# A change to a kernel

A Trainium2 kernel in Tile for eight cores. Each change is traced through the code before it is run; then its result is given, and at the end why.

## The inputs

From the reference program:

~~~python
kernel_name = 'mk_xattn_ffn_d1_seqx_r2_a729a8'
~~~

The reference program's inputs, by name, type and shape, before any split over the cores:

~~~text
x: bfloat16 [8, 1024, 512]
ctx_768: bfloat16 [8, 64, 384]
L0_xattn_Wq: bfloat16 [512, 512]
L0_xattn_bq: bfloat16 [512]
L0_xattn_Wk: bfloat16 [384, 512]
L0_xattn_bk: bfloat16 [512]
L0_xattn_Wv: bfloat16 [384, 512]
L0_xattn_bv: bfloat16 [512]
L0_xattn_Wo: bfloat16 [512, 512]
L0_xattn_bo: bfloat16 [512]
L0_ffn_W1: bfloat16 [512, 2048]
L0_ffn_b1: bfloat16 [2048]
L0_ffn_quantum_phases: bfloat16 [2048]
L0_ffn_quantum_weights_real: bfloat16 [2048]
L0_ffn_quantum_weights_imag: bfloat16 [2048]
L0_ffn_W2: bfloat16 [2048, 512]
L0_ffn_b2: bfloat16 [512]
~~~

## The kernel

This version passes the check below.

~~~python
import math
from contextlib import ExitStack
from concourse import mybir
from concourse.dve_ops import TENSOR_ADD_SAT
from concourse.libnrt import PhysicalAddress, get_dma_mask_from_physical, logical_to_physical_core_id
from concourse.masks import make_identity
F32, BF16, I32 = mybir.dt.float32, mybir.dt.bfloat16, mybir.dt.int32
ACT = mybir.ActivationFunctionType
ALU = mybir.AluOpType
ET = mybir.EngineType
TURN = 6.28318
A_TURN = 0.1 / (2 * math.pi)
BIG = 3.3895e38
P, D, S, NT, HD, DFF, KEYS, CC = 128, 512, 1024, 8, 32, 2048, 64, 384
COL = 0.00052
LAT_SAME, LAT_X, HOLD = 0.13, 0.18, 0.4
def input_shard_spec():
    b = ("core_a", "core_b", "hbm")
    return {"x": (b, None, None), "ctx_768": (b, None, None)}
class Buf:
    def __init__(self, make=None, tag=None):
        self.make, self.tag, self.writers, self.users, self.ap_ = make, tag, [], [], None
        self.left, self.end, self.live = 0, 0.0, False
    @property
    def ap(self):
        if self.ap_ is None:
            self.ap_ = self.make()
        return self.ap_
class Op:
    pass
class Planner:
    def __init__(self, caps):
        self.ops, self.caps = [], caps
    def op(self, eng, prio, fn, r=(), w=(), rw=(), after=(), table=None, lat=0.0):
        o = Op()
        o.eng, o.prio, o.fn, o.table, o.lat = eng, prio, fn, table, lat
        o.deps = list(after)
        for b in list(r) + list(rw):
            o.deps += b.writers
        for b in rw:
            o.deps += b.users
        o.bufs = list(dict.fromkeys(list(r) + list(w) + list(rw)))
        for b in o.bufs:
            b.users.append(o)
            b.left += 1
        for b in list(w) + list(rw):
            b.writers.append(o)
        o.deps = [d for d in dict.fromkeys(o.deps) if d is not o]
        o.done, o.i = None, len(self.ops)
        self.ops.append(o)
        return o
    def plan(self):
        free = {}
        table = "exp"
        slots = {t: [0.0] * n for t, n in self.caps.items()}
        kids, ready, left = {}, [], {}
        for o in self.ops:
            left[o] = len(o.deps)
            for d in o.deps:
                kids.setdefault(d, []).append(o)
            if not o.deps:
                ready.append(o)
        order = []
        def start(o, e):
            t = free.get(e, 0.0)
            for d in o.deps:
                t = max(t, d.done + d.lat + (LAT_SAME if d.on == e else LAT_X))
            need = {}
            for b in o.bufs:
                if b.tag and not b.live:
                    need[b.tag] = need.get(b.tag, 0) + 1
            for tag, n in need.items():
                if len(slots[tag]) < n:
                    return None
                t = max(t, sorted(slots[tag])[n - 1] + (LAT_X if sorted(slots[tag])[n - 1] else 0))
            return t
        while ready:
            cand = []
            for o in ready:
                best = None
                for e, dur in o.eng.items():
                    t = start(o, e)
                    if t is None:
                        continue
                    if o.table and o.table != table:
                        dur += 1.3
                    if best is None or t + dur < best[0]:
                        best = (t + dur, t, e)
                if best:
                    cand.append((best[1], o, best[2], best[0]))
            assert cand, "planner is stuck"
            t0, o0, e0, _ = min(cand, key=lambda c: (c[0], c[1].prio, c[1].i))
            t, o, e, end = min((c for c in cand if c[2] == e0 and c[0] <= t0 + 0.02), key=lambda c: (c[1].prio, c[1].i))
            hot = [c for c in cand if c[2] == e0 and c[1].prio <= o.prio - 4 and c[0] < t + HOLD * (end - t)]
            if hot:
                t, o, e, end = min(hot, key=lambda c: (c[0], c[1].prio, c[1].i))
            if o.table:
                table = o.table
            for b in o.bufs:
                if b.tag and not b.live:
                    slots[b.tag].sort()
                    slots[b.tag].pop(0)
                    b.live = True
            o.on, o.t, o.done = e, t, end
            free[e] = end
            order.append(o)
            ready.remove(o)
            for b in o.bufs:
                b.left -= 1
                b.end = max(b.end, end + o.lat)
                if b.tag and not b.left:
                    slots[b.tag].append(b.end)
            for k in kids.get(o, ()):
                left[k] -= 1
                if not left[k]:
                    ready.append(k)
        assert len(order) == len(self.ops)
        return sorted(order, key=lambda o: (o.t, o.i))
def kernel(tc, ins, outs):
    nc = tc.nc
    x, ctx, out = ins["x"], ins["ctx_768"], outs[0]
    g = lambda n: ins["L0_xattn_" + n]
    f = lambda n: ins["L0_ffn_" + n]
    pe, dve, act, pool = nc.tensor, nc.vector, nc.scalar, nc.gpsimd
    caps = {"ps": 8, "big": 4, "aT": 4, "fr": 3, "ki": 2, "sv": 3, "z": 2, "hn": 3, "on": 2, "h2": 2, "f1": 5, "sm": 8}
    pl = Planner(caps)
    with ExitStack() as es:
        con = es.enter_context(tc.sbuf_pool(name="con", bufs=1))
        work = es.enter_context(tc.sbuf_pool(name="work", bufs=2))
        ps = es.enter_context(tc.psum_pool(name="ps", bufs=8))
        def W(shape, dt, tag):
            return Buf(lambda: work.tile(shape, dt, name=tag, tag=tag, bufs=caps[tag]), tag)
        def PS(shape, dt=F32):
            return Buf(lambda: ps.tile(shape, dt, name="ps", tag="ps", bufs=8), "ps")
        def C(shape, dt, name):
            t = con.tile(shape, dt, name=name)
            b = Buf()
            b.ap_ = t
            return b
        def sub(ap):
            b = Buf()
            b.ap_ = ap
            return b
        def sub0():
            b = Buf()
            b.ap_ = True
            return b
        xs = con.tile([P, NT, D], BF16, name="xs")
        xv = x[0].rearrange("(t p) d -> p t d", p=P)
        ctxs, wq, wo = C([KEYS, CC], BF16, "ctxs"), C([P, 4, D], BF16, "wq"), C([P, 4, D], BF16, "wo")
        wkv = W([P, 2, 4, D], BF16, "big")
        wvB = sub0()
        w1, w2 = C([P, 4, DFF], BF16, "w1"), C([P, 16, D], BF16, "w2")
        prA, prB = C([8, P], BF16, "prA"), C([64, P], BF16, "prB")
        bvr, bob, b2b = C([1, D], BF16, "bvr"), C([P, D], BF16, "bob"), C([P, D], BF16, "b2b")
        xt = [sub(xs[:, t, :]) for t in range(NT)]
        ot = [sub(xs[:, t, :]) for t in range(NT)]
        recv = con.tile([P, 7, NT, D], BF16, name="recv")
        def load(q, arrive, fn, w):
            o = pl.op({q + "dma%d" % len(pl.ops): arrive}, -1, None, w=w)
            fn()
            return o
        kp = lambda ap: ap.rearrange("(k p) n -> p k n", p=P)
        row = lambda ap: ap.rearrange("(o c) -> o c", o=1)
        col = lambda ap: ap.rearrange("(r c) -> r c", c=P)
        sp = nc.sync
        load("sp", 2.7, lambda: sp.dma_start(out=xs[:, 0, :], in_=xv[:, 0, :]), xt[0:1])
        load("ac", 3.2, lambda: act.dma_start(out=xs[:, 1:4, :], in_=xv[:, 1:4, :]), xt[1:4])
        load("sp", 4.2, lambda: sp.dma_start(out=ctxs.ap[:], in_=ctx[0]), [ctxs])
        load("ac", 5.2, lambda: act.dma_start(out=wkv.ap[:, 0, 0:3, :], in_=kp(g("Wk")[:, :])), [wkv])
        load("sp", 5.2, lambda: sp.dma_start(out=prA.ap[0:4, :], in_=col(g("bq")[:])), [prA])
        load("ac", 7.0, lambda: act.dma_start(out=wq.ap[:], in_=kp(g("Wq")[:, :])), [wq])
        load("sp", 5.2, lambda: sp.dma_start(out=prA.ap[4:8, :], in_=col(g("bk")[:])), [prA])
        load("ac", 9.8, lambda: act.dma_start(out=wkv.ap[:, 1, 0:3, :], in_=kp(g("Wv")[:, :])), [wvB])
        load("sp", 8.5, lambda: sp.dma_start(out=xs[:, 4:8, :], in_=xv[:, 4:8, :]), xt[4:8])
        load("sp", 9.8, lambda: sp.dma_start(out=bvr.ap[:], in_=row(g("bv")[:])), [bvr])
        load("sp", 11.0, lambda: sp.dma_start(out=bob.ap[:], in_=g("bo")[:].partition_broadcast(P)), [bob])
        load("sp", 12.0, lambda: sp.dma_start(out=wo.ap[:], in_=kp(g("Wo")[:, :])), [wo])
        for r0, n in enumerate(("b1", "quantum_phases", "quantum_weights_real", "quantum_weights_imag")):
            load("sp", 13.5, lambda: sp.dma_start(out=prB.ap[16 * r0:16 * r0 + 16, :], in_=col(f(n)[:])), [prB])
        load("sp", 14.5, lambda: sp.dma_start(out=b2b.ap[:], in_=f("b2")[:].partition_broadcast(P)), [b2b])
        ident, ones, mhalf = C([P, P], BF16, "ident"), C([1, P], BF16, "ones"), C([P, 4], F32, "mhalf")
        vbd = C([P, 2, 4, 66], BF16, "vbd")
        dve.memset(mhalf.ap[:], -0.5)
        dve.memset(ones.ap[:], 1.0)
        dve.memset(vbd.ap[:], 0.0)
        for j in range(2):
            dve.memset(vbd.ap[j * KEYS:(j + 1) * KEYS, :, :, 33 * j + 32:33 * j + 33], 1.0)
        make_identity(nc, ident.ap[:])
        warm = PS([P, D])
        vflat = vbd.ap[:].rearrange("p a b c -> p (a b c)")
        def warmup(e):
            for _ in range(9):
                pe.matmul(warm.ap[:], lhsT=vflat[:, 0:P], rhs=vflat[:, 0:D], start=True, stop=True)
        pl.op({"PE": 4.0}, -1, warmup, w=[warm])
        def transposes(pr, src_ap, dst_ap, n, w, r_src, w_dst, engines=("ACT", "DVE"), part=P, xbar=False):
            if xbar:
                return pl.op({"SP": 1.16}, pr, lambda e: sp.dma_start_transpose(out=dst_ap(), in_=src_ap()[:]), r=[r_src], w=[w_dst], lat=1.5)
            pt = PS([P, 4, P], BF16)
            def tp(e):
                for k in range(n):
                    pe.transpose(pt.ap[:, k, 0:part] if part < P else pt.ap[:, k, :], src_ap()[:, k * P:(k + 1) * P], ident.ap[0:part, 0:part])
            pl.op({"PE": n * 0.07}, pr, tp, r=[r_src, ident], w=[pt])
            cost = {"ACT": 0.06 + n * P / 1200, "DVE": 0.07 + n * P / 1920}
            def ev(e):
                (act.copy if e == "ACT" else dve.tensor_copy)(dst_ap(), pt.ap[:, 0:n, 0:part])
            return pl.op({e: cost[e] for e in engines}, pr, ev, r=[pt], w=[w_dst])
        bqk = C([P, 8], F32, "bqk")
        ptA = PS([P, 4, P], BF16)
        pl.op({"PE": 0.07}, 0, lambda e: pe.transpose(ptA.ap[:, 0, 0:8], prA.ap[:, :], ident.ap[0:8, 0:8]), r=[prA, ident], w=[ptA])
        pl.op({"DVE": 0.1}, 0, lambda e: dve.tensor_copy(bqk.ap[:], ptA.ap[:, 0, 0:8]), r=[ptA], w=[bqk])
        bq, bk = bqk.ap[:, 0:4], bqk.ap[:, 4:8]
        ctxT = C([P, 3, P], BF16, "ctxT")
        kT = C([P, 4, KEYS], BF16, "kT")
        ptc = PS([P, 4, P], BF16)
        def tctx(e):
            for k in range(3):
                pe.transpose(ptc.ap[:, k, 0:KEYS], ctxs.ap[:, k * P:(k + 1) * P], ident.ap[0:KEYS, 0:KEYS])
        pl.op({"PE": 0.2}, 5, tctx, r=[ctxs, ident], w=[ptc])
        for h in range(2):
            def ev(e, h=h):
                (act.copy if e == "ACT" else dve.tensor_copy)(ctxT.ap[:, :, h * KEYS:(h + 1) * KEYS], ptc.ap[:, 0:3, 0:KEYS])
            pl.op({"ACT": 0.22, "DVE": 0.17}, 5, ev, r=[ptc], w=[ctxT])
        for m in range(4):
            pk = PS([P, D])
            def mm(e, m=m, pk=pk):
                for k in range(3):
                    pe.matmul(pk.ap[:, 0:KEYS], lhsT=wkv.ap[:, 0, k, m * P:(m + 1) * P], rhs=ctxT.ap[:, k, 0:KEYS], start=k == 0, stop=k == 2)
            pl.op({"PE": 0.2}, 5, mm, r=[wkv, ctxT], w=[pk])
            def ev(e, m=m, pk=pk):
                if e == "ACT":
                    act.activation(kT.ap[:, m, :], pk.ap[:, 0:KEYS], ACT.Identity, bias=bk[:, m:m + 1], scale=1.0)
                else:
                    dve.tensor_scalar(out=kT.ap[:, m, :], in0=pk.ap[:, 0:KEYS], scalar1=bk[:, m:m + 1], scalar2=None, op0=ALU.add)
            pl.op({"ACT": 0.2, "DVE": 0.19}, 5, ev, r=[pk, bqk], w=[kT])
        pv = PS([P, D])
        def mmv(e):
            for k in range(3):
                pe.matmul(pv.ap[:], lhsT=ctxT.ap[:, k, :], rhs=wkv.ap[:, 1, k, :], start=k == 0, stop=False)
            pe.matmul(pv.ap[:], lhsT=ones.ap[:], rhs=bvr.ap[:], start=False, stop=True)
        pl.op({"PE": 4 * 512 * COL}, 5, mmv, r=[wkv, wvB, ctxT, bvr, ones], w=[pv])
        for j in range(2):
            for m2 in range(2):
                def ev(e, j=j, m2=m2):
                    pr = slice(j * KEYS, (j + 1) * KEYS)
                    c0 = (2 * m2 + j) * P
                    (act.copy if e == "ACT" else dve.tensor_copy)(vbd.ap[pr, m2, :, 33 * j:33 * j + 32], pv.ap[pr, c0:c0 + P].rearrange("p (r d) -> p r d", d=HD))
                pl.op({"ACT": 0.18, "DVE": 0.2}, 5, ev, r=[pv], w=[vbd])
        def stats(pr, srcs, eng_src):
            n = len(srcs)
            sm = W([P, 32], F32, "sm")
            st = lambda i: sm.ap[:, 6 * i:6 * i + 6]
            mv = lambda i: sm.ap[:, 12 + 2 * i:14 + 2 * i]
            b1_ = []
            for i, (b, ap) in enumerate(srcs):
                pl.op({"DVE": 0.61}, pr, lambda e, i=i, ap=ap: dve.bn_stats(out=st(i), in_=ap()), r=[b], w=[sm])
            for i, (b, ap) in enumerate(srcs):
                pl.op({"DVE": 0.08}, pr, lambda e, i=i: dve.bn_aggr(out=mv(i), in_=st(i)), rw=[sm])
            pl.op({"DVE": 0.075}, pr, lambda e: dve.tensor_scalar(out=sm.ap[:, 16:16 + n], in0=sm.ap[:, 13:13 + 2 * n:2] if n > 1 else sm.ap[:, 13:14], scalar1=1e-5, scalar2=None, op0=ALU.add), rw=[sm])
            pl.op({"Pool": 0.5 if n == 1 else 0.67}, pr, lambda e: pool.tensor_tensor(out=sm.ap[:, 20:20 + n], in0=sm.ap[:, 16:16 + n], in1=mhalf.ap[:, 0:n], op=ALU.pow), rw=[sm])
            pl.op({"DVE": 0.08}, pr, lambda e: dve.scalar_tensor_tensor(out=sm.ap[:, 24:24 + n], in0=sm.ap[:, 12:12 + 2 * n:2] if n > 1 else sm.ap[:, 12:13], scalar=-1.0, in1=sm.ap[:, 20:20 + n], op0=ALU.mult, op1=ALU.mult), rw=[sm])
            return sm, lambda i: sm.ap[:, 20 + i:21 + i], lambda i: sm.ap[:, 24 + i:25 + i]
        def scale(e, dst, src, rstd, nmr):
            if e == "ACT":
                act.activation(dst, src, ACT.Identity, bias=nmr, scale=rstd)
                return
            (dve if e == "DVE" else pool).tensor_scalar(out=dst, in0=src, scalar1=rstd, scalar2=nmr, op0=ALU.mult, op1=ALU.add)
        xb = con.tile([P, NT, D], F32, name="xb")
        xbB = [sub(xb[:, t, :]) for t in range(NT)]
        pTt = [W([P, 2, 4, D], BF16, "big") for _ in range(2)]
        qTt = [W([P, 4, D], BF16, "aT") for _ in range(2)]
        hTt = [W([P, 4, D], BF16, "aT") for _ in range(2)]
        exps = []
        def attn1(c, lo, n, pr):
            hT, qT, pT = hTt[c], qTt[c], pTt[c]
            cs = slice(lo, lo + n)
            hTg, qTg = [], []
            step = 1 if c == 0 else 2
            for t0 in range(c * 4 + lo // P, c * 4 + (lo + n) // P, step):
                sm, rstd, nmr = stats(pr, [(xt[t0 + i], lambda i=i, t0=t0: xs[:, t0 + i, :]) for i in range(step)], None)
                for i in range(step):
                    t = t0 + i
                    hn = W([P, D], BF16, "hn")
                    pl.op({"DVE": 0.33} if c == 0 else {"DVE": 0.33, "Pool": 0.75}, pr, lambda e, t=t, i=i, hn=hn, rstd=rstd, nmr=nmr: scale(e, hn.ap[:], xs[:, t, :], rstd(i), nmr(i)), r=[xt[t], sm], w=[hn])
                    k0 = (t - 4 * c) * P
                    hTg.append(transposes(pr, lambda hn=hn: hn.ap, lambda k0=k0: hT.ap[:, :, k0:k0 + P], 4, None, hn, hT, xbar=c == 1))
            for m in range(4):
                pq = PS([P, D])
                def mm(e, m=m, pq=pq):
                    for k in range(4):
                        pe.matmul(pq.ap[:, 0:n], lhsT=wq.ap[:, k, m * P:(m + 1) * P], rhs=hT.ap[:, k, cs], start=k == 0, stop=k == 3)
                o = pl.op({"PE": 4 * n * COL}, pr, mm, r=[wq], w=[pq], after=hTg)
                o.bufs.append(hT); hT.users.append(o); hT.left += 1
                def ev(e, m=m, pq=pq):
                    if e == "ACT":
                        act.activation(qT.ap[:, m, cs], pq.ap[:, 0:n], ACT.Identity, bias=bq[:, m:m + 1], scale=1.0)
                    else:
                        dve.tensor_scalar(out=qT.ap[:, m, cs], in0=pq.ap[:, 0:n], scalar1=bq[:, m:m + 1], scalar2=None, op0=ALU.add)
                qTg.append(pl.op({"ACT": 0.145 + n / 1200, "DVE": 0.13 + n / 960}, pr, ev, r=[pq, bqk], w=[qT]))
            res = []
            for m2 in range(2):
                sc = [PS([P, D]) for _ in range(4)]
                def mm(e, m2=m2, sc=sc):
                    for j in range(2):
                        m = 2 * m2 + j
                        for r in range(4):
                            rr = slice(32 * r, 32 * r + 32)
                            pe.matmul(sc[r].ap[j * KEYS:(j + 1) * KEYS, 0:n], lhsT=kT.ap[rr, m, :], rhs=qT.ap[rr, m, cs], start=True, stop=True)
                o = pl.op({"PE": 0.15 + 2 * n * COL}, pr, mm, r=[kT], w=sc, after=qTg[2 * m2:2 * m2 + 2])
                o.bufs.append(qT); qT.users.append(o); qT.left += 1
                for r in range(4):
                    e_ = pl.op({"ACT": 0.05 + n / 1200}, pr, lambda e, m2=m2, r=r, s=sc[r]: act.activation(pT.ap[:, m2, r, cs], s.ap[:, 0:n], ACT.Exp, scale=HD ** -0.5),
                               r=[sc[r]], w=[pT], table="exp")
                    exps.append(e_)
                    res.append(e_)
            return res, hTg
        h2Tt = [C([P, 4, D], BF16, "h2T%d" % c) for c in range(2)]
        oTt = [W([P, 4, D], BF16, "aT") for _ in range(2)]
        def attn2(c, i, ready, pr):
            t, ts = c * 4 + i, slice(i * P, (i + 1) * P)
            by_pe = c == 1
            pT, oT = pTt[c], oTt[c]
            on = W([P, 2, 2, 4, HD], BF16, "on")
            sm = W([P, 32], F32, "sm")
            rc = lambda m2: sm.ap[:, 8 * m2:8 * m2 + 8].rearrange("p (r j) -> p r j", j=2)
            for m2 in range(2):
                po = PS([P, 4, 2, 33])
                def mm(e, m2=m2, po=po):
                    for r in range(4):
                        pe.matmul(po.ap[:, r, :, :], lhsT=pT.ap[:, m2, r, ts], rhs=vbd.ap[:, m2, r, :], start=True, stop=True)
                o = pl.op({"PE": 0.16}, pr, mm, r=[vbd], w=[po], after=ready[4 * m2:4 * m2 + 4])
                o.bufs.append(pT); pT.users.append(o); pT.left += 1
                a = pl.op({"DVE": 0.12}, pr, lambda e, m2=m2, po=po: dve.reciprocal(rc(m2), po.ap[:, :, :, 32]), r=[po], w=[sm])
                pl.op({"DVE": 0.34}, pr, lambda e, m2=m2, po=po: dve.tensor_tensor(
                    out=on.ap[:, m2, :, :, :].rearrange("p j r d -> p r j d"), in0=po.ap[:, :, :, 0:32],
                    in1=rc(m2).unsqueeze(3).to_broadcast([P, 4, 2, HD]), op=ALU.mult), r=[po, sm], w=[on], after=[a])
            tp = transposes(pr, lambda: on.ap[:].rearrange("p a b c d -> p (a b c d)"), lambda: oT.ap[:, :, ts], 4, None, on, oT, xbar=c == 1)
            pa = PS([P, D])
            def mm(e):
                for k in range(4):
                    pe.matmul(pa.ap[:], lhsT=oT.ap[:, k, ts], rhs=wo.ap[:, k, :], start=k == 0, stop=k == 3 and not by_pe)
                if by_pe:
                    pe.matmul(pa.ap[:], lhsT=ident.ap[:], rhs=xs[:, t, :], start=False, stop=False)
                    pe.matmul(pa.ap[:], lhsT=ident.ap[:], rhs=bob.ap[:], start=False, stop=True)
            o = pl.op({"PE": (6 if by_pe else 4) * D * COL}, pr, mm, r=[wo, xt[t], bob] if by_pe else [wo], w=[pa], after=[tp])
            o.bufs.append(oT); oT.users.append(o); oT.left += 1
            if by_pe:
                pl.op({"ACT": 0.48}, pr, lambda e: act.copy(xb[:, t, :], pa.ap[:]), r=[pa], w=[xbB[t]])
            else:
                pl.op({"Pool": 1.11}, pr - 1, lambda e: pool.tensor_tensor(out=xb[:, t, :], in0=xs[:, t, :], in1=bob.ap[:], op=ALU.add), r=[bob, xt[t]], w=[xbB[t]])
                pl.op({"DVE": 0.61}, pr, lambda e: dve.tensor_tensor(out=xb[:, t, :], in0=pa.ap[:], in1=xb[:, t, :], op=ALU.add), r=[pa], rw=[xbB[t]])
            sm2, rstd, nmr = stats(pr, [(pa, lambda: pa.ap[:])] if by_pe else [(xbB[t], lambda: xb[:, t, :])], None)
            h2 = W([P, D], BF16, "h2")
            pl.op({"DVE": 0.46, "ACT": 0.71}, pr, lambda e: scale(e, h2.ap[:], xb[:, t, :], rstd(0), nmr(0)), r=[xbB[t], sm2], w=[h2])
            return transposes(pr, lambda: h2.ap, lambda: h2Tt[c].ap[:, :, ts], 4, None, h2, h2Tt[c], xbar=c == 1)
        prT = C([P, 64], F32, "prT")
        phb = C([P, 8, 16], F32, "phb")
        ti = C([P, 16], I32, "ti")
        ptB = PS([P, 4, P], BF16)
        fb, fs, cq = phb.ap[:, 0, :], phb.ap[:, 1, :], phb.ap[:, 2, :]
        b1 = prT.ap[:, 0:16]
        def phases():
            pl.op({"PE": 0.07}, 25, lambda e: pe.transpose(ptB.ap[:, 0, 0:64], prB.ap[:, :], ident.ap[0:64, 0:64]), r=[prB, ident], w=[ptB])
            pl.op({"DVE": 0.14}, 25, lambda e: dve.tensor_copy(prT.ap[:], ptB.ap[:, 0, 0:64]), r=[ptB], w=[prT])
            th, wre, wim = (prT.ap[:, 16 * i:16 * i + 16] for i in (1, 2, 3))
            tt, tq, sn, cs = (phb.ap[:, i, :] for i in (3, 4, 5, 6))
            def angles(e):
                for dst, ph in ((tt, 0.0), (tq, 0.25)):
                    dve.tensor_scalar(out=ti.ap[:], in0=th, scalar1=1.0 / (2 * math.pi), scalar2=ph, op0=ALU.mult, op1=ALU.add)
                    dve.scalar_tensor_tensor(out=dst, in0=th, scalar=1.0 / (2 * math.pi), in1=ti.ap[:], op0=ALU.mult, op1=ALU.subtract)
                dve.tensor_scalar(out=tq, in0=tq, scalar1=0.25, scalar2=None, op0=ALU.add)
                dve.scalar_tensor_tensor(out=fb, in0=b1, scalar=A_TURN, in1=tt, op0=ALU.mult, op1=ALU.add)
                dve.tensor_scalar(out=fs, in0=fb, scalar1=TURN, scalar2=None, op0=ALU.mult)
            def sines(e):
                act.activation(sn, tt, ACT.Sin, scale=TURN)
                act.activation(cs, tq, ACT.Sin, scale=TURN)
            def weights(e):
                dve.tensor_mul(cs, cs, wre)
                dve.tensor_mul(sn, sn, wim)
                dve.tensor_add(cs, cs, sn)
                dve.scalar_tensor_tensor(out=cq, in0=cs, scalar=0.1, in1=wim, op0=ALU.mult, op1=ALU.mult)
            pl.op({"DVE": 1.2}, 25, angles, r=[prT], w=[phb])
            o = pl.op({"ACT": 0.25}, 25, sines, rw=[phb], after=exps, table="sin")
            pl.op({"DVE": 0.7}, 25, weights, r=[prT], rw=[phb])
            return o
        def ffn1(c, pr, h2ops, first):
            acts = [W([P, 8, D], BF16, "big") for _ in range(2)]
            done = []
            for k in range(16):
                ph = Buf(lambda: ps.tile([P, D], F32, name="ps", tag="ps", bufs=8), "ps")
                lim = Buf(None, "f1")
                ki, fr, sv, z = W([P, D], I32, "ki"), W([P, D], F32, "fr"), W([P, D], BF16, "sv"), W([P, D], BF16, "z")
                ac = acts[k // 8]
                def mm(e, k=k, ph=ph):
                    for kk in range(4):
                        pe.matmul(ph.ap[:], lhsT=w1.ap[:, kk, k * P:(k + 1) * P], rhs=h2Tt[c].ap[:, kk, :], start=kk == 0, stop=kk == 3)
                pl.op({"PE": 4 * D * COL}, pr + k * 0.1, mm, r=[w1], w=[ph, lim], after=h2ops)
                def ki_(e, k=k, ph=ph, ki=ki):
                    if e == "ACT":
                        act.activation(ki.ap[:], ph.ap[:], ACT.Identity, bias=fb[:, k:k + 1], scale=A_TURN)
                    else:
                        dve.tensor_scalar(out=ki.ap[:], in0=ph.ap[:], scalar1=A_TURN, scalar2=fb[:, k:k + 1], op0=ALU.mult, op1=ALU.add)
                pl.op({"ACT": 0.572}, pr + k * 0.1, ki_, r=[ph, phb], w=[ki])
                pl.op({"DVE": 0.602}, pr + k * 0.1, lambda e, ph=ph, ki=ki, fr=fr: dve.scalar_tensor_tensor(
                    out=fr.ap[:], in0=ph.ap[:], scalar=A_TURN, in1=ki.ap[:], op0=ALU.mult, op1=ALU.subtract), r=[ph, ki], w=[fr])
                pl.op({"ACT": 0.614}, pr + k * 0.1, lambda e, k=k, fr=fr, sv=sv: act.activation(
                    sv.ap[:], fr.ap[:], ACT.Sin, bias=fs[:, k:k + 1], scale=TURN), r=[fr, phb], w=[sv], table="sin", after=[first])
                pl.op({"Pool": 0.745}, pr + k * 0.1, lambda e, k=k, sv=sv, z=z: pool.tensor_scalar(
                    out=z.ap[:], in0=sv.ap[:], scalar1=cq[:, k:k + 1], scalar2=b1[:, k:k + 1], op0=ALU.mult, op1=ALU.add), r=[sv, phb], w=[z])
                done.append(pl.op({"DVE": 0.602}, pr + k * 0.1, lambda e, k=k, z=z, ph=ph, ac=ac: dve.custom_op(
                    TENSOR_ADD_SAT, out=ac.ap[:, k % 8, :], in0=z.ap[:], in1=ph.ap[:], s0=BIG, s1=0.0), r=[z, ph, lim], w=[ac]))
            return acts, done
        def add_b2(c, after, engs):
            for t in range(4 * c, 4 * c + 4):
                pl.op(engs, 35, lambda e, t=t: (dve if e == "DVE" else pool).tensor_tensor(out=xb[:, t, :], in0=xb[:, t, :], in1=b2b.ap[:], op=ALU.add), r=[b2b], rw=[xbB[t]], after=after)
        PIECES = [(t, 0, D) for t in range(NT - 1)] + [(NT - 1, 0, D // 2), (NT - 1, D // 2, D)]
        def ffn2(c, pr, acts, done):
            for t, lo, hi in PIECES:
                i = t - 4 * c
                if not 0 <= i < 4:
                    continue
                po = PS([P, D])
                for q in range(4):
                    def mm(e, q=q, po=po, i=i, lo=lo, hi=hi):
                        for k in range(4 * q, 4 * q + 4):
                            pe.matmul(po.ap[:, 0:hi - lo], lhsT=acts[k // 8].ap[:, k % 8, i * P:(i + 1) * P], rhs=w2.ap[:, k, lo:hi], start=k == 0, stop=k == 15)
                    o = pl.op({"PE": 4 * (hi - lo) * COL}, pr + i, mm, r=[w2], w=[po], after=done[4 * q:4 * q + 4])
                    b = acts[q // 2]
                    o.bufs.append(b); b.users.append(o); b.left += 1
                pl.op({"DVE": 0.07 + (hi - lo) / 960}, pr + i, lambda e, po=po, t=t, lo=lo, hi=hi: dve.tensor_tensor(
                    out=xs[:, t, lo:hi], in0=po.ap[:, 0:hi - lo], in1=xb[:, t, lo:hi], op=ALU.add), r=[po, xbB[t]], w=[ot[t]])
        def send(cc, k):
            t, lo, hi = PIECES[k]
            for arm in tc.SwitchCoreId([ET.Pool, ET.SP], n=128):
                rank = arm.logical % 8
                base = arm.logical - rank
                dst = logical_to_physical_core_id(base, arm.node_id_4)
                dpa = PhysicalAddress.from_phys(dst, arm.node_id_4)
                if rank:
                    cc.remote_dma(recv[:, rank - 1, t, lo:hi], xs[:, t, lo:hi], remote_sem=cc.sems[k], pid=dpa.pnc, routing_id=dpa.rid,
                                  dma_engine_mask=get_dma_mask_from_physical(arm.pa.phys, dst))
                else:
                    if k == 0:
                        cc.wait_entry_barrier(synchronizes=[recv[:]])
                    inc = 0
                    for r in range(1, 8):
                        src = logical_to_physical_core_id(base + r, arm.node_id_4)
                        inc += bin(get_dma_mask_from_physical(src, dst)).count("1")
                    nc.sync.dma_start(out=out[0, t * P:(t + 1) * P, lo:hi], in_=xs[:, t, lo:hi])
                    cc.wait_inc(cc.sems[k], inc, acquire=[recv[:, :, t, lo:hi]])
                    nc.sync.dma_start(out=out[1:8, t * P:(t + 1) * P, lo:hi].rearrange("b p d -> p b d"), in_=recv[:, :, t, lo:hi])
        def wload(w_, src, n, after):
            for h in range(2):
                pl.op({"SP": 0.57}, 15, lambda e, h=h: sp.dma_start(out=w_.ap[:, n * h:n * h + n, :], in_=kp(f(src)[n * h * P:n * (h + 1) * P, :])), w=[w_], after=after, lat=6.5)
        rA = [attn1(0, 0, 256, 1)[0], attn1(0, 256, 256, 2)[0]]
        rB, hTB = attn1(1, 0, 512, 10)
        wload(w1, "W1", 2, hTB)
        first = phases()
        hA = [attn2(0, i, rA[i // 2], 3 + 0.5 * i) for i in range(4)]
        aA, dA = ffn1(0, 20, hA, first)
        hB = [attn2(1, i, rB, 12 + 0.5 * i) for i in range(4)]
        wload(w2, "W2", 8, hB)
        aB, dB = ffn1(1, 30, hB, first)
        add_b2(0, dA[12:13], {"Pool": 1.11})
        add_b2(1, dB[14:15], {"Pool": 1.11})
        ffn2(0, 40, aA, dA)
        ffn2(1, 50, aB, dB)
        order = pl.plan()
        print("planned", max(o.done for o in order))
        last = max(i for i, o in enumerate(order) if o.on == "SP")
        with tc.manual_schedule(engines={ET.PE, ET.DVE, ET.Activation, ET.Pool, ET.SP}):
            for o in order[:last + 1]:
                if o.fn is not None:
                    o.fn(o.on)
            with tc.collective(replica_groups=[list(range(8))], shared_outs=[recv[:]], sems=len(PIECES)) as cc:
                for o in order[last + 1:]:
                    o.fn(o.on)
                for k in range(len(PIECES)):
                    send(cc, k)
~~~

## The check

Each version is built for the chip and then run in the instruction-level simulator with its race detector on. The run must end, and the outputs must be finite and agree with the reference within bounds. A version can fail by a data race, a semaphore race, a deadlock, NaN or inf, wrong values, a read of memory that it has not written, or a refusal by the build. The simulator fills memory that was never written with NaN and refuses most reads of bytes that still belong to an earlier tile. Tile gives a tile its slot at its first write; tiles of one tag take their slots in the order in which the code first writes them, while other ready work may be reordered; a deadlock over slots is found when the kernel is built.

## Change 1, to the kernel above

~~~diff
--- before.py
+++ after.py
@@ -31,9 +31,9 @@
 class Planner:
     def __init__(self, caps):
         self.ops, self.caps = [], caps
-    def op(self, eng, prio, fn, r=(), w=(), rw=(), after=(), table=None, lat=0.0):
+    def op(self, eng, prio, fn, r=(), w=(), rw=(), after=(), table=None, lat=0.0, also=()):
         o = Op()
-        o.eng, o.prio, o.fn, o.table, o.lat = eng, prio, fn, table, lat
+        o.eng, o.prio, o.fn, o.table, o.lat, o.also = eng, prio, fn, table, lat, also
         o.deps = list(after)
         for b in list(r) + list(rw):
             o.deps += b.writers
@@ -62,7 +62,7 @@
                 ready.append(o)
         order = []
         def start(o, e):
-            t = free.get(e, 0.0)
+            t = max([free.get(x, 0.0) for x in (e,) + o.also])
             for d in o.deps:
                 t = max(t, d.done + d.lat + (LAT_SAME if d.on == e else LAT_X))
             need = {}
@@ -102,7 +102,8 @@
                     slots[b.tag].pop(0)
                     b.live = True
             o.on, o.t, o.done = e, t, end
-            free[e] = end
+            for x in (e,) + o.also:
+                free[x] = end
             order.append(o)
             ready.remove(o)
             for b in o.bufs:
@@ -316,13 +317,14 @@
             return res, hTg
         h2Tt = [C([P, 4, D], BF16, "h2T%d" % c) for c in range(2)]
         oTt = [W([P, 4, D], BF16, "aT") for _ in range(2)]
-        def attn2(c, i, ready, pr):
+        rall = con.tile([P, NT, 2, 4, 2], F32, name="rall")
+        rB_ = [sub(rall[:, t]) for t in range(NT)]
+        onecol = C([P, 1], BF16, "onecol")
+        dve.memset(onecol.ap[:], 1.0)
+        def values(c, i, ready, pr):
             t, ts = c * 4 + i, slice(i * P, (i + 1) * P)
-            by_pe = c == 1
             pT, oT = pTt[c], oTt[c]
             on = W([P, 2, 2, 4, HD], BF16, "on")
-            sm = W([P, 32], F32, "sm")
-            rc = lambda m2: sm.ap[:, 8 * m2:8 * m2 + 8].rearrange("p (r j) -> p r j", j=2)
             for m2 in range(2):
                 po = PS([P, 4, 2, 33])
                 def mm(e, m2=m2, po=po):
@@ -330,11 +332,72 @@
                         pe.matmul(po.ap[:, r, :, :], lhsT=pT.ap[:, m2, r, ts], rhs=vbd.ap[:, m2, r, :], start=True, stop=True)
                 o = pl.op({"PE": 0.16}, pr, mm, r=[vbd], w=[po], after=ready[4 * m2:4 * m2 + 4])
                 o.bufs.append(pT); pT.users.append(o); pT.left += 1
-                a = pl.op({"DVE": 0.12}, pr, lambda e, m2=m2, po=po: dve.reciprocal(rc(m2), po.ap[:, :, :, 32]), r=[po], w=[sm])
+                a = pl.op({"DVE": 0.12}, pr, lambda e, m2=m2, po=po: dve.reciprocal(rall[:, t, m2], po.ap[:, :, :, 32]), r=[po], w=[rB_[t]])
                 pl.op({"DVE": 0.34}, pr, lambda e, m2=m2, po=po: dve.tensor_tensor(
                     out=on.ap[:, m2, :, :, :].rearrange("p j r d -> p r j d"), in0=po.ap[:, :, :, 0:32],
-                    in1=rc(m2).unsqueeze(3).to_broadcast([P, 4, 2, HD]), op=ALU.mult), r=[po, sm], w=[on], after=[a])
-            tp = transposes(pr, lambda: on.ap[:].rearrange("p a b c d -> p (a b c d)"), lambda: oT.ap[:, :, ts], 4, None, on, oT, xbar=c == 1)
+                    in1=rall[:, t, m2].unsqueeze(3).to_broadcast([P, 4, 2, HD]), op=ALU.mult), r=[po], w=[on], after=[a])
+            return transposes(pr, lambda: on.ap[:].rearrange("p a b c d -> p (a b c d)"), lambda: oT.ap[:, :, ts], 4, None, on, oT, xbar=c == 1)
+        def exact(c, X, Y, s_, ex, sm, on):
+            pT, oT, qT = pTt[c].ap, oTt[c].ap, qTt[c].ap
+            n = 4 * KEYS
+            s3 = s_[:, 0:n].rearrange("p (h k) -> p h k", k=KEYS)
+            yb = Y[:].bitcast(BF16)[:, 0:4 * P].rearrange("p (k c) -> p k c", c=P)
+            po = Y[:, 0:264].rearrange("p (r j d) -> p r j d", r=4, j=2)
+            rc = sm[:, 8:16].rearrange("p (r j) -> p r j", j=2)
+            o2 = on[:].rearrange("p a b c d -> p (a b c d)")
+            for i in range(4):
+                ts = slice(i * P, (i + 1) * P)
+                for r in range(4):
+                    rr = slice(32 * r, 32 * r + 32)
+                    for m in range(4):
+                        pe.matmul(X[:, m * KEYS:(m + 1) * KEYS], lhsT=qT[rr, m, ts], rhs=kT.ap[rr, m, :], start=True, stop=True)
+                    dve.tensor_scalar(out=s_[:, 0:n], in0=X[:, 0:n], scalar1=HD ** -0.5, scalar2=10000.0, op0=ALU.mult, op1=ALU.min)
+                    dve.tensor_scalar(out=s_[:, 0:n], in0=s_[:, 0:n], scalar1=-10000.0, scalar2=None, op0=ALU.max)
+                    dve.tensor_reduce(out=sm[:, 0:4], in_=s3, axis=mybir.AxisListType.X, op=ALU.max)
+                    dve.tensor_tensor(out=s3, in0=s3, in1=sm[:, 0:4].unsqueeze(2).to_broadcast([P, 4, KEYS]), op=ALU.subtract)
+                    act.activation(ex[:, 0:n], s_[:, 0:n], ACT.Exp)
+                    for m2 in range(2):
+                        pe.transpose(yb[:, m2, :], ex[:, m2 * P:(m2 + 1) * P], ident.ap[:])
+                    dve.tensor_copy(pT[:, :, r, ts], yb[:, 0:2, :])
+                for m2 in range(2):
+                    for r in range(4):
+                        pe.matmul(po[:, r, :, :], lhsT=pT[:, m2, r, ts], rhs=vbd.ap[:, m2, r, :], start=True, stop=True)
+                    dve.reciprocal(rc, po[:, :, :, 32])
+                    dve.tensor_tensor(out=on[:, m2, :, :, :].rearrange("p j r d -> p r j d"), in0=po[:, :, :, 0:32],
+                                      in1=rc.unsqueeze(3).to_broadcast([P, 4, 2, HD]), op=ALU.mult)
+                for k in range(4):
+                    pe.transpose(yb[:, k, :], o2[:, k * P:(k + 1) * P], ident.ap[:])
+                dve.tensor_copy(oT[:, :, ts], yb[:])
+            if c == 1:
+                act.activation(ti_f.ap[:], mhalf.ap[:, 0:1], ACT.Sin)
+        ti_f = C([P, 1], F32, "ti_f")
+        FORCE = False
+        def guard(c, tps, pr):
+            gs = C([P, 4], F32, "gs%d" % c)
+            gb = C([P, 1], BF16, "gb%d" % c)
+            gi = C([1, 1], I32, "gi%d" % c)
+            rows = rall[:, 4 * c:4 * c + 4].rearrange("p t a b c -> p (t a b c)")
+            pg = PS([P, D])
+            pl.op({"DVE": 0.14}, pr, lambda e: dve.tensor_reduce(out=gs.ap[:, 0:1], in_=rows, axis=mybir.AxisListType.X, op=ALU.min), r=rB_[4 * c:4 * c + 4], w=[gs])
+            pl.op({"DVE": 0.14}, pr, lambda e: dve.tensor_reduce(out=gs.ap[:, 1:2], in_=rows, axis=mybir.AxisListType.X, op=ALU.max), r=rB_[4 * c:4 * c + 4], w=[gs])
+            pl.op({"DVE": 0.08}, pr, lambda e: dve.tensor_scalar(out=gs.ap[:, 2:3], in0=gs.ap[:, 0:1], scalar1=1e-30, scalar2=None, op0=ALU.is_ge), rw=[gs])
+            pl.op({"DVE": 0.08}, pr, lambda e: dve.scalar_tensor_tensor(out=gb.ap[:], in0=gs.ap[:, 1:2], scalar=1e30, in1=gs.ap[:, 2:3], op0=ALU.is_le, op1=ALU.mult), r=[gs], w=[gb])
+            pl.op({"PE": 0.05}, pr, lambda e: pe.matmul(pg.ap[0:1, 0:1], lhsT=gb.ap[:], rhs=onecol.ap[:], start=True, stop=True), r=[gb], w=[pg])
+            pl.op({"DVE": 0.08}, pr, lambda e: dve.tensor_copy(gi.ap[:], pg.ap[0:1, 0:1]), r=[pg], w=[gi])
+            tmp = [PS([P, D]), PS([P, D]), W([P, D], F32, "fr"), W([P, D], BF16, "sv"), W([P, 32], F32, "sm"), W([P, 2, 2, 4, HD], BF16, "on")]
+            def branch(e):
+                tiles = [b.ap for b in tmp]
+                good = nc.values_load(gi.ap[0:1, 0:1], engines=[ET.PE, ET.DVE, ET.Activation], min_val=0, max_val=P)
+                with tc.If(good < (P + 1 if FORCE else P), preferred_fallthrough_block=False):
+                    exact(c, *tiles)
+            o = pl.op({"PE": 0.4}, pr, branch, r=[gi], w=tmp, after=tps, lat=0.0, also=("DVE", "ACT"))
+            for b in (pTt[c], oTt[c], qTt[c]):
+                o.bufs.append(b); b.users.append(o); b.left += 1
+            return o
+        def attn2(c, i, tp, pr):
+            t, ts = c * 4 + i, slice(i * P, (i + 1) * P)
+            by_pe = c == 1
+            oT = oTt[c]
             pa = PS([P, D])
             def mm(e):
                 for k in range(4):
@@ -342,7 +405,7 @@
                 if by_pe:
                     pe.matmul(pa.ap[:], lhsT=ident.ap[:], rhs=xs[:, t, :], start=False, stop=False)
                     pe.matmul(pa.ap[:], lhsT=ident.ap[:], rhs=bob.ap[:], start=False, stop=True)
-            o = pl.op({"PE": (6 if by_pe else 4) * D * COL}, pr, mm, r=[wo, xt[t], bob] if by_pe else [wo], w=[pa], after=[tp])
+            o = pl.op({"PE": (6 if by_pe else 4) * D * COL}, pr, mm, r=[wo, xt[t], bob] if by_pe else [wo], w=[pa], after=tp)
             o.bufs.append(oT); oT.users.append(o); oT.left += 1
             if by_pe:
                 pl.op({"ACT": 0.48}, pr, lambda e: act.copy(xb[:, t, :], pa.ap[:]), r=[pa], w=[xbB[t]])
@@ -456,9 +519,13 @@
         rB, hTB = attn1(1, 0, 512, 10)
         wload(w1, "W1", 2, hTB)
         first = phases()
-        hA = [attn2(0, i, rA[i // 2], 3 + 0.5 * i) for i in range(4)]
+        vA = [values(0, i, rA[i // 2], 3 + 0.5 * i) for i in range(4)]
+        iA = guard(0, vA, 5)
+        hA = [attn2(0, i, [iA, vA[i]], 5.5 + 0.5 * i) for i in range(4)]
         aA, dA = ffn1(0, 20, hA, first)
-        hB = [attn2(1, i, rB, 12 + 0.5 * i) for i in range(4)]
+        vB = [values(1, i, rB, 12 + 0.5 * i) for i in range(4)]
+        iB = guard(1, vB, 13)
+        hB = [attn2(1, i, [iB, vB[i]], 14 + 0.5 * i) for i in range(4)]
         wload(w2, "W2", 8, hB)
         aB, dB = ffn1(1, 30, hB, first)
         add_b2(0, dA[12:13], {"Pool": 1.11})
~~~

### Trace

1. The hunks, in order.
- `Planner.op` gains `also=()`, stored on the op. It touches no memory.
- `start` takes the maximum of `free` over `(e,) + o.also`; placement sets `free[x] = end` for all of them.
- `attn2` is split. `values` keeps the value matmuls, normalisation and transpose. Reciprocals move from the `sm` tag to `rall` [P,8,2,4,2] F32 with sub-buffers `rB_`. `onecol` [P,1] BF16 is added.
- `exact` is a recomputation that reads qT, kT, vbd and ident, and writes pT and oT through six temporaries.
- `guard` adds `gs`, `gb` and `gi` per c, one `ps` tile `pg`, and a branch op with tags ps×2, fr, sv, sm and on.
- The new `attn2` takes `tp` as a list of dependencies.
- The calls become `values`, `guard`, `attn2` for each c.

2. Planner. `(e,) + o.also` joins tuples, since the default is `()` and the branch passes `("DVE", "ACT")`. Those strings are the keys used by `free`. Could a DVE op land between the branch's start and end? The branch's t is at least `free["DVE"]` and `free["ACT"]`, and afterwards both become its end, so the final sort by `(o.t, o.i)` keeps one order per engine. The functions are called in that order, and Tile derives its dependencies from it.

3. Space, since the total is near the limit. `con` before the change, in bytes per partition:
- xs 8192, ctxs 768, wq 4096, wo 4096, w1 16384, w2 16384: 49920.
- prA and prB 512, bvr, bob and b2b 3072, recv 7·8·512·2 = 57344: 110848.
- ident 256, ones 256, mhalf 16, vbd 1056, bqk 32, ctxT 768, kT 512: 113744.
- xb 16384, both h2T 8192, prT 256, phb 512, ti 64: 139152.

`work`: big 32768, aT 16384, fr 6144, ki 4096, sv 3072, z 2048, hn 3072, on 2048, h2 2048, sm 1024, giving 72704. The sum is 211856. The Trainium skill's SBUF page gives 224 KiB less 16 KiB of descriptor scratch, about 208 KiB, so about 1,000 bytes were left.

The additions are rall 512, onecol 2, gs 2·16, gb 2·2, gi 2·4 and ti_f 4: 562 raw, total 212418. Rounded to 32 bytes per tile they are 512+32+64+64+64+32 = 768, and mhalf grows by 16: 212640, leaving about 200. Rounding to 128 bytes would exceed the limit: mhalf, vbd, bqk and ti grow by 368 and the additions become 1536, total 213760. Padding of 32 bytes over 128 partitions fits; any private constants of the builder are not printed. This closes as a fit with a thin margin, and stays the main doubt.

4. `rall`. For t=0, m2=0, `dve.reciprocal(rall[:, t, m2], po.ap[:, :, :, 32])` writes [P,4,2]; m2=1 writes the other eight values. The last trip, t=7, does likewise. Is any part read unwritten? The guard reads `rall[:, 4 * c:4 * c + 4]`, 64 values, with `r=rB_[4 * c:4 * c + 4]`, whose writers are both reciprocals of each of four tiles. All bytes are written first. The multiply has `after=[a]`, so its order holds too.

5. Guard arithmetic. Columns 0 and 1 of `gs` are written by the two reductions. `is_ge` is `rw=[gs]`, so it follows both; the `is_le` op has `r=[gs]`, all three writers. `gb` holds 0 or 1 in BF16. The matmul with lhsT [128,1] and rhs [128,1] gives [1,1] in F32, at most 128 and exact. `onecol` is memset at the top. The copy from PSUM to SBUF I32 is on VectorE, which may read PSUM. Nothing here accumulates in BF16. A sum of 64 ordinary exponentials has a reciprocal far inside 1e-30 to 1e30, so `good` is 128, `good < P` is false, and the block is skipped on ordinary inputs.

6. Legality of `exact`, which is built even when skipped. X gets four matmuls of lhsT [32,128] and rhs [32,64] at columns m·64, all in row tile r. The skill's PSUM page warns of different row tiles in one bank; here r changes only after DVE reads X and the transposes follow through `s_` and `ex`, and Tile orders the next write to X after that read. Each `start=True` clears bits, not data, and nothing accumulates, so earlier columns survive. `yb` is 512 BF16 values (1024 bytes) and `po` 264 F32 (1056 bytes), both inside the 2 KiB of Y. The transposes write BF16 from BF16. Head layout: columns m·64 with m=2·m2+j become rows j·64+key of pT[:, m2, r], matching `attn1`. Both m2 halves of `on` are written before `o2` is read. Only PE, DVE and ACT are used, the three engines given to `values_load`.

7. Order around the branch. It has `after=tps` (all four transposes), and those follow all value matmuls through `on`. So pT and oT are overwritten only after their first use. The readers have `after=[iA, vA[i]]`. qT, pT and oT each get `b.left += 1`, so their slots are held past the branch. For c=1, oT is first written by transposing DMAs on SP; the dependency and Tile's wait cover the later DVE write. Those transposes remain on one queue.

8. Slots and deadlock. aT has 4 slots for hT0, qT0, hT1, qT1, oT0, oT1. qT now lives until the guard, which needs oT. Does that form a cycle? hT0 is freed by the q matmuls of both halves, which need no oT, so oT0 has a slot; hT1 does the same for oT1. big: wkv is freed early, aA takes two slots, and pT0 and pT1 are freed at their guards before aB. `on` has 2 slots, and all four earlier ones are dead once `tps` are done. ps, fr, sv and sm are taken and returned by the single branch op, so nothing is held while waiting. `pg` lives for two ops. No cycle appears.

9. Tiles first written inside the conditional block. `tiles = [b.ap for b in tmp]` is made outside, and the first writes are inside. When the block is skipped, the release must still count. Tile takes an `If` as one unit and emits its semaphores; how it balances the skipped path is not printed. `SwitchCoreId` in `send` already places conditional code under the manual schedule, but that alone does not settle this.

10. Collective tail. `last` is the last SP op. The guards precede `hB`, and the W2 load follows `hB`, so both branches run before the collective opens. `send` and its semaphores are unaltered.

11. Weighing. No order, shape or unwritten read fails. The riskiest new access is the conditional overwrite of pT and oT, closed by `after=tps` and by `[iB, vB[i]]` in `attn2`. The remaining doubts are the margin of about 200 bytes and the conditional's slot handling. A pass is expected; a refusal over space would be the likeliest failure.

Verdict before the run: it passes the check (chance of passing: 70 in 100).

### Result

The version passed the check.

## Why change 1 passed

A near version deadlocked:

~~~text
concourse.bass_interp.DeadlockException: Deadlock detected!
Tile ps_1194 (needed by I-1193, BassTileConditionalBlock from kernel.py::397) is waiting for a slot of tag 'ps' (without tag= or offset=, a tile's tag is its name) of pool 'ps' (bufs=8); only 4 of that tag's slots are held (by ps_1098, ps_1121, ps_1131, ps_1165), but this control-flow block can't start until as many are free as its body uses.
If the tiles on a line above must be live at the same time, raise bufs= for their tag or give some of them another tag.
[cut]
~~~

From that version to this one (the hunks that bear on the fault; 2 others are left out):

~~~diff
--- before.py
+++ after.py
@@ -338,43 +338,35 @@
                     in1=rall[:, t, m2].unsqueeze(3).to_broadcast([P, 4, 2, HD]), op=ALU.mult), r=[po], w=[on], after=[a])
             return transposes(pr, lambda: on.ap[:].rearrange("p a b c d -> p (a b c d)"), lambda: oT.ap[:, :, ts], 4, None, on, oT, xbar=c == 1)
-        def exact(c):
+        def exact(c, X, Y, s_, ex, sm, on):
             pT, oT, qT = pTt[c].ap, oTt[c].ap, qTt[c].ap
+            n = 4 * KEYS
+            s3 = s_[:, 0:n].rearrange("p (h k) -> p h k", k=KEYS)
+            yb = Y[:].bitcast(BF16)[:, 0:4 * P].rearrange("p (k c) -> p k c", c=P)
+            po = Y[:, 0:264].rearrange("p (r j d) -> p r j d", r=4, j=2)
+            rc = sm[:, 8:16].rearrange("p (r j) -> p r j", j=2)
+            o2 = on[:].rearrange("p a b c d -> p (a b c d)")
             for i in range(4):
                 ts = slice(i * P, (i + 1) * P)
-                sc = [ps.tile([P, D], F32, name="ps", tag="ps", bufs=8) for _ in range(4)]
-                for m in range(4):
-                    for r in range(4):
-                        rr = slice(32 * r, 32 * r + 32)
-                        pe.matmul(sc[r][:, m * KEYS:(m + 1) * KEYS], lhsT=qT[rr, m, ts], rhs=kT.ap[rr, m, :], start=True, stop=True)
                 for r in range(4):
-                    s_ = work.tile([P, D], F32, name="fr", tag="fr", bufs=caps["fr"])
-                    ex = work.tile([P, D], BF16, name="sv", tag="sv", bufs=caps["sv"])
-                    sm = work.tile([P, 32], F32, name="sm", tag="sm", bufs=caps["sm"])
-                    n = 4 * KEYS
-                    s3 = s_[:, 0:n].rearrange("p (h k) -> p h k", k=KEYS)
-                    dve.tensor_scalar(out=s_[:, 0:n], in0=sc[r][:, 0:n], scalar1=HD ** -0.5, scalar2=10000.0, op0=ALU.mult, op1=ALU.min)
+                    rr = slice(32 * r, 32 * r + 32)
+                    for m in range(4):
+                        pe.matmul(X[:, m * KEYS:(m + 1) * KEYS], lhsT=qT[rr, m, ts], rhs=kT.ap[rr, m, :], start=True, stop=True)
+                    dve.tensor_scalar(out=s_[:, 0:n], in0=X[:, 0:n], scalar1=HD ** -0.5, scalar2=10000.0, op0=ALU.mult, op1=ALU.min)
                     dve.tensor_scalar(out=s_[:, 0:n], in0=s_[:, 0:n], scalar1=-10000.0, scalar2=None, op0=ALU.max)
                     dve.tensor_reduce(out=sm[:, 0:4], in_=s3, axis=mybir.AxisListType.X, op=ALU.max)
                     dve.tensor_tensor(out=s3, in0=s3, in1=sm[:, 0:4].unsqueeze(2).to_broadcast([P, 4, KEYS]), op=ALU.subtract)
                     act.activation(ex[:, 0:n], s_[:, 0:n], ACT.Exp)
-                    pt = ps.tile([P, 4, P], BF16, name="ps", tag="ps", bufs=8)
                     for m2 in range(2):
-                        pe.transpose(pt[:, m2, :], ex[:, m2 * P:(m2 + 1) * P], ident.ap[:])
-                    dve.tensor_copy(pT[:, :, r, ts], pt[:, 0:2, :])
-                on = work.tile([P, 2, 2, 4, HD], BF16, name="on", tag="on", bufs=caps["on"])
-                sm = work.tile([P, 32], F32, name="sm", tag="sm", bufs=caps["sm"])
+                        pe.transpose(yb[:, m2, :], ex[:, m2 * P:(m2 + 1) * P], ident.ap[:])
+                    dve.tensor_copy(pT[:, :, r, ts], yb[:, 0:2, :])
                 for m2 in range(2):
-                    po = ps.tile([P, 4, 2, 33], F32, name="ps", tag="ps", bufs=8)
                     for r in range(4):
                         pe.matmul(po[:, r, :, :], lhsT=pT[:, m2, r, ts], rhs=vbd.ap[:, m2, r, :], start=True, stop=True)
-                    rc = sm[:, 8 * m2:8 * m2 + 8].rearrange("p (r j) -> p r j", j=2)
                     dve.reciprocal(rc, po[:, :, :, 32])
                     dve.tensor_tensor(out=on[:, m2, :, :, :].rearrange("p j r d -> p r j d"), in0=po[:, :, :, 0:32],
                                       in1=rc.unsqueeze(3).to_broadcast([P, 4, 2, HD]), op=ALU.mult)
-                pt = ps.tile([P, 4, P], BF16, name="ps", tag="ps", bufs=8)
-                o2 = on[:].rearrange("p a b c d -> p (a b c d)")
                 for k in range(4):
-                    pe.transpose(pt[:, k, :], o2[:, k * P:(k + 1) * P], ident.ap[:])
-                dve.tensor_copy(oT[:, :, ts], pt[:])
+                    pe.transpose(yb[:, k, :], o2[:, k * P:(k + 1) * P], ident.ap[:])
+                dve.tensor_copy(oT[:, :, ts], yb[:])
             if c == 1:
                 act.activation(ti_f.ap[:], mhalf.ap[:, 0:1], ACT.Sin)
@@ -393,9 +385,14 @@
             pl.op({"PE": 0.05}, pr, lambda e: pe.matmul(pg.ap[0:1, 0:1], lhsT=gb.ap[:], rhs=onecol.ap[:], start=True, stop=True), r=[gb], w=[pg])
             pl.op({"DVE": 0.08}, pr, lambda e: dve.tensor_copy(gi.ap[:], pg.ap[0:1, 0:1]), r=[pg], w=[gi])
+            tmp = [PS([P, D]), PS([P, D]), W([P, D], F32, "fr"), W([P, D], BF16, "sv"), W([P, 32], F32, "sm"), W([P, 2, 2, 4, HD], BF16, "on")]
             def branch(e):
+                tiles = [b.ap for b in tmp]
                 good = nc.values_load(gi.ap[0:1, 0:1], engines=[ET.PE, ET.DVE, ET.Activation], min_val=0, max_val=P)
                 with tc.If(good < (P + 1 if FORCE else P), preferred_fallthrough_block=False):
-                    exact(c)
-            return pl.op({"PE": 0.4}, pr, branch, r=[gi], after=tps, lat=0.0, also=("DVE", "ACT"))
+                    exact(c, *tiles)
+            o = pl.op({"PE": 0.4}, pr, branch, r=[gi], w=tmp, after=tps, lat=0.0, also=("DVE", "ACT"))
+            for b in (pTt[c], oTt[c], qTt[c]):
+                o.bufs.append(b); b.users.append(o); b.left += 1
+            return o
         def attn2(c, i, tp, pr):
             t, ts = c * 4 + i, slice(i * P, (i + 1) * P)
~~~

The likeliest place to break is the conditional block's PSUM demand. All eight `ps` slots serve one tag, and the order is fixed by `tc.manual_schedule`. The message states the rule: "this control-flow block can't start until as many are free as its body uses".

The near version called `ps.tile(..., tag="ps", bufs=8)` inside `exact`: four `sc`, four `pt`, two `po` and one last `pt` per `i`, 11 calls, 44 over four trips. Its branch op had only `r=[gi]`, so `start` reserved no slot. The block was placed while ps_1098, ps_1121, ps_1131 and ps_1165 held four of eight, and the four free did not suffice. Their remaining users likely stand behind the block in the fixed order; the message does not name them.

Here `tmp` holds two `PS([P, D])` and four `work` tiles, reused as X, Y, `s_`, `ex`, `sm` and `on` on every trip. `w=tmp` puts them in `o.bufs`, so `need[b.tag]` makes `start` wait for two `ps` slots and one each of the other tags. The loop adding pT, oT and qT to `o.bufs` keeps the planner from reusing those slots before the branch.

On inputs where `good` is 128 the body of `exact` is skipped, so its arithmetic is likely not run.

On a chip. No chip run of this version is shown, and a pass in the simulator leaves that open.

The trace in hindsight. The forecast was right. 

Step 8 decided it: the branch's temporaries are "taken and returned by the single branch op", which is what `w=tmp` does for the planner. It did not name the rule that the whole block waits for all its slots at once.

Steps 3 and 9 rested on unprinted builder behaviour. The pass settles both for the build: the total, recounted at 212640 bytes against about 212,800 with 32-byte rounding, fits, and tiles first written inside this conditional block cause no deadlock here. Step 6's legality is settled only as far as the build checks it.

To carry over. When a conditional block under a fixed schedule uses pool tiles, count the slots of each tag its body needs, and check that the op placing the block reserves that many while other tiles of the tag are live.
